# A change to a kernel

A Trainium2 kernel in raw Bass. Each change is traced through the code before it is run; then its result is given, and at the end why.

## The inputs

From the reference program:

~~~python
kernel_name = 'mk_dlrm_tower_d1_rec_r8_b9d384'
~~~

The reference program's inputs, by name, type and shape:

~~~text
dense_ctx: float32 [2048, 16]
ids: int32 [2048, 32]
tbl_0: float32 [1250, 256]
tbl_1: float32 [12500, 256]
tbl_2: float32 [1000, 256]
tbl_3: float32 [1250, 256]
tbl_4: float32 [1000, 256]
tbl_5: float32 [1000, 256]
tbl_6: float32 [1000, 256]
tbl_7: float32 [1250, 256]
tbl_8: float32 [1000, 256]
tbl_9: float32 [1000, 256]
tbl_10: float32 [1250, 256]
tbl_11: float32 [1250, 256]
tbl_12: float32 [12500, 256]
tbl_13: float32 [12500, 256]
tbl_14: float32 [1000, 256]
tbl_15: float32 [12500, 256]
tbl_16: float32 [12500, 256]
tbl_17: float32 [1250, 256]
tbl_18: float32 [1000, 256]
tbl_19: float32 [12500, 256]
tbl_20: float32 [1250, 256]
tbl_21: float32 [12500, 256]
tbl_22: float32 [12500, 256]
tbl_23: float32 [1250, 256]
tbl_24: float32 [1000, 256]
tbl_25: float32 [1250, 256]
tbl_26: float32 [1000, 256]
tbl_27: float32 [1000, 256]
tbl_28: float32 [1250, 256]
tbl_29: float32 [1000, 256]
tbl_30: float32 [1000, 256]
tbl_31: float32 [1250, 256]
W_top1: float32 [512, 512]
b_top1: float32 [512]
W_top2: float32 [512, 256]
b_top2: float32 [256]
W_top3: float32 [256, 1]
~~~

## The kernel

This version passes the check below. Lines that stand in the diff are not repeated here, as marked.

~~~python
from contextlib import ExitStack
import numpy as np
import concourse.bass as bass
import concourse.mybir as mybir
FIELDS = 32
D = 256
P = 128
BATCH = 2048
CONTEXT = 16
HALF = FIELDS // 2
PAIRS = FIELDS * (FIELDS - 1) // 2
CYCLIC = FIELDS * (HALF - 1)
# ... lines 13 to 21 stand in the diff
def pair_order():
    upper = np.zeros((FIELDS, FIELDS), np.int64)
    rows, cols = np.triu_indices(FIELDS, k=1)
    upper[rows, cols] = upper[cols, rows] = np.arange(PAIRS)
    upper = upper[np.ix_(SLOTS, SLOTS)]
    order = [upper[i, (i + k) % FIELDS] for i in range(FIELDS) for k in range(1, HALF)]
    order += [upper[i, i + HALF] for i in range(HALF)]
    order += list(range(PAIRS, PAIRS + CONTEXT))
    return np.array(order)
def dlrm_tower(nc, dense_ctx, ids, small_ids, tables, w1, b1, w2, b2, w3, out):
    fp32 = mybir.dt.float32
    fp32r = mybir.dt.float32r
    int32 = mybir.dt.int32
    ALU = mybir.AluOpType
    ACT = mybir.ActivationFunctionType
    CHUNKS = D // P
    QUADS = P // FIELDS
    GROUPS = P // QUADS
    FEATURES = PAIRS + CONTEXT
    COLS = FIELDS - 1
    KC = FEATURES // P
    M1 = HIDDEN1 // P
    ZROW = FIELDS + HALF
# ... lines 45 to 84 stand in the diff
            return ctx.enter_context(nc.sbuf_tensor(name, shape, dt))
        def psum(name, shape):
            return ctx.enter_context(nc.psum_tensor(name, shape, fp32))
# ... lines 88 to 101 stand in the diff
        w2_sb = sbuf("w2_sb", [P, M1, HIDDEN2])
        w3_sb = sbuf("w3_sb", [P, HIDDEN2])
        b1_sb = sbuf("b1_sb", [P, M1])
        b2_sb = sbuf("b2_sb", [P, HIDDEN2])
        ident = sbuf("ident", [P, P])
# ... lines 107 to 120 stand in the diff
                 w1_sb[0:SP, :, :].rearrange("p k n -> p (k n)").rearrange("p (r d) -> p r d", r=SUB)]
        square = products[:, 0:COLS * ZROW].rearrange("p (i j) -> p i j", j=ZROW)
        diagonal = products[:, :].rearrange("p (i k) -> p i k", k=ZROW + 1)
        row_ids_in = [sem(f"row_ids_in{i}") for i in range(2)]
        ids_across_in = [sem(f"ids_across_in{i}") for i in range(IDS_RING)]
        dense_in = sem("dense_in")
# ... lines 127 to 143 stand in the diff
        gram_done = sem("gram_done")
        unfolded = sem("unfolded")
        wrapped = sem("wrapped")
        picked = sem("picked")
        ft_done = sem("ft_done")
        ft_kept = sem("ft_kept")
        h1_done = sem("h1_done")
        last_h1_done = sem("last_h1_done")
        h1_kept = sem("h1_kept")
        h2_done = sem("h2_done")
        h2_kept = sem("h2_kept")
        y_done = sem("y_done")
        y_turned = sem("y_turned")
        y_kept = sem("y_kept")
# ... lines 158 to 182 stand in the diff
                    sp.wait_ge(low_ready, i - STAGES + 1)
                table = tables[i].rearrange("(p r) d -> p r d", r=SUB)
                sp.dma_start(stage[i % STAGES][0:SP_WIDE, :, :], table[0:SP_WIDE, :, :],
                             ).then_inc(stage_in[i % STAGES], 16)
                sp.dma_start(stage[i % STAGES][SP_WIDE:SP, :, :], table[SP_WIDE:SP, :, :],
                             ).then_inc(stage_in[i % STAGES], 16)
            def load_dense(t):
                if t > 0:
                    sp.wait_ge(ft_done, t)
                sp.dma_start(features[:, PAIRS:FEATURES], dense_ctx[t * P:(t + 1) * P, :]).then_inc(dense_in, 16)
            sp.dma_start(row_ids[:, 0, :], ids[:, 0, :]).then_inc(row_ids_in[0], 16)
            load_ids(0)
            load_table(0)
            load_table(1)
            sp.dma_start(row_ids[:, 1:TILES, :], ids[:, 1:TILES, :]).then_inc(row_ids_in[1], 16)
            for n in range(1, IDS_RING):
# ... lines 199 to 239 stand in the diff
                               base=0, pattern=[[-1, P]], channel_multiplier=1).then_inc(ident_ready, 1)
            pool.iota(row_numbers[:, :], pattern=[[1, SUB]], base=0,
                      channel_multiplier=SUB).then_inc(row_numbers_ready, 1)
            for n in range(len(UNITS)):
                gather(n)
# ... lines 245 to 284 stand in the diff
                    at = g % BANK_GROUPS * COLS
                    for c in range(CHUNKS):
                        for q in range(QUADS):
                            s = q * FIELDS + g
                            last = pe.matmul(gram_ps[q * FIELDS:(q + 1) * FIELDS, g // BANK_GROUPS, at:at + COLS],
                                             turned[:, c, s, :], turned[:, c, s, 0:COLS],
                                             start=(c == 0), stop=(c == CHUNKS - 1))
                if portion == PARTS - 1:
                    last.then_inc(gram_done, 1)
            def turn_features(t):
                pe.wait_ge(picked, t * PICKS + 1)
                if t > 0:
                    pe.wait_ge(y_done, t)
                for c in range(KC):
                    if c == KC - 1:
                        pe.wait_ge(picked, (t + 1) * PICKS)
                        pe.wait_ge(dense_in, (t + 1) * 16)
                    last = pe.transpose(top_ps[:, c * P:(c + 1) * P], features[:, c * P:(c + 1) * P], ident[:, :])
                last.then_inc(ft_done, 1)
            def layer1(t, m):
                if m == 0:
                    pe.wait_ge(ft_kept, t + 1)
                    if t == 0:
                        pe.wait_ge(weights_in, 16 * LOADED)
                bank = last_h1[m] if t == TILES - 1 else top_ps
                for c in range(KC):
                    last = pe.matmul(bank[:, m * P:(m + 1) * P], w1_sb[:, c, m * P:(m + 1) * P],
                                     features_t[:, c, :], start=(c == 0), stop=(c == KC - 1))
                if t == TILES - 1:
                    last.then_inc(last_h1_done, 1)
                elif m == M1 - 1:
                    last.then_inc(h1_done, 1)
            def layer2(t):
                if t < TILES - 1:
                    pe.wait_ge(h1_kept, (t + 1) * M1)
                for c in range(M1):
                    if t == TILES - 1:
                        pe.wait_ge(h1_kept, t * M1 + c + 1)
                    last = pe.matmul((last_h2 if t == TILES - 1 else top_ps)[:, 0:HIDDEN2], hidden1[:, c, :],
                                     w2_sb[:, c, :], start=(c == 0), stop=(c == M1 - 1))
                last.then_inc(h2_done, 1)
            def keep_running(times):
# ... lines 327 to 364 stand in the diff
            layer2(TILES - 1)
            pe.wait_ge(y_done, TILES)
            pe.transpose(top_ps[0:TILES, 0:P], y_sb[:, :], ident[:, :]).then_inc(y_turned, 1)
# ... lines 368 to 395 stand in the diff
                               square[:, FIELDS - HALF + 1:COLS, 0:HALF], ACT.Copy).then_inc(wrapped, 1)
                act.wait_ge(wrapped, t + 1)
                if t > 0:
                    act.wait_ge(ft_done, t)
                else:
                    act.wait_ge(low_ready, SMALL)
                cyclic = features[:, 0:CYCLIC].rearrange("p (i k) -> p i k", i=FIELDS)
                act.activation(cyclic[:, 0:COLS, :], diagonal[:, 0:COLS, 1:HALF], ACT.Copy).then_inc(picked, 1)
                act.activation(cyclic[:, COLS, :], square[:, 0:HALF - 1, COLS], ACT.Copy).then_inc(picked, 1)
                act.activation(features[:, CYCLIC:PAIRS], diagonal[:, 0:HALF, HALF], ACT.Copy).then_inc(picked, 1)
            def keep_features(t):
                act.wait_ge(ft_done, t + 1)
                if t > 0:
                    act.wait_ge(h1_done, t)
                act.activation(features_t, top_ps[:, :].rearrange("p (k s) -> p k s", k=KC),
                               ACT.Copy).then_inc(ft_kept, 1)
            def keep_hidden1(t):
                if t < TILES - 1:
                    act.wait_ge(h1_done, t + 1)
                if t == 0:
                    act.wait_ge(weights_in, 16 * LOADED)
                else:
                    act.wait_ge(h2_done, t)
                for m in range(M1):
                    if t == TILES - 1:
                        act.wait_ge(last_h1_done, m + 1)
# ... lines 422 to 472 stand in the diff
            act.wait_ge(y_turned, 1)
            act.activation(y_rows, top_ps[0:TILES, 0:P], ACT.Copy).then_inc(y_kept, 1)
# ... lines 475 to 488 stand in the diff
                    dve.wait_ge(picked, t * PICKS)
                grams = gram_ps[:, :, 0:BANK_GROUPS * COLS].rearrange("p b (g j) -> p j b g", j=COLS)
                dve.transpose(square[:, 0:COLS, 0:FIELDS], grams).then_inc(unfolded, 1)
            def last_layers(t):
                dve.wait_ge(h2_done, t + 1)
                if t == 0:
                    dve.wait_ge(weights_in, 16 * LOADED)
                else:
                    dve.wait_ge(y_done, t)
                bank = last_h2 if t == TILES - 1 else top_ps
                biased = bank[:, HIDDEN2:2 * HIDDEN2]
                dve.tensor_tensor(biased, bank[:, 0:HIDDEN2], b2_sb[:, :], ALU.add).then_inc(h2_kept, 1)
                dve.wait_ge(h2_kept, t + 1)
                dve.scalar_tensor_tensor(out=weighted, in0=biased, scalar=0.0, in1=w3_sb[:, :],
                                         op0=ALU.max, op1=ALU.mult, accum_out=y_sb[:, t:t + 1]).then_inc(y_done, 1)
            def split_low(i):
# ... lines 505 to 525 stand in the diff
def kernel(**inputs):
    import concourse.bacc as bacc
    from concourse.bass_utils import run_bass_kernel_spmd
    nc = bacc.Bacc("TRN2", target_bir_lowering=False, num_devices=1)
    laid = {name: np.ascontiguousarray(a) for name, a in inputs.items()}
    laid["W_top1"] = np.ascontiguousarray(laid["W_top1"][pair_order()])
    by_slot = laid["ids"][:, SLOTS]
    laid["small_ids"] = np.ascontiguousarray(by_slot[:, :SMALL].T)
    laid["ids"] = np.ascontiguousarray(by_slot.reshape(TILES, P, FIELDS).transpose(1, 0, 2))
    laid["b_top1"] = np.ascontiguousarray(laid["b_top1"].reshape(-1, P).T)
    arrays, aps = {}, {}
    for name, a in laid.items():
        arrays[f"in_{name}"] = a
        aps[name] = nc.dram_tensor(f"in_{name}", a.shape, mybir.dt.from_np(a.dtype), kind="ExternalInput").ap()
    out = nc.dram_tensor("out_y", (BATCH, 1), mybir.dt.float32, kind="ExternalOutput").ap()
    dlrm_tower(nc, aps["dense_ctx"], aps["ids"], aps["small_ids"], [aps[f"tbl_{f}"] for f in SLOTS],
               aps["W_top1"], aps["b_top1"], aps["W_top2"], aps["b_top2"], aps["W_top3"], out)
    r = run_bass_kernel_spmd(nc, [arrays], core_ids=[0])
    return r.results[0]["out_y"]
~~~

## The check

Each version is built for the chip and then run in the instruction-level simulator with its race detector on. The run must end, and the outputs must be finite and agree with the reference within bounds. A version can fail by a data race, a semaphore race, a deadlock, NaN or inf, wrong values, a read of memory that it has not written, or a refusal by the build. The simulator fills memory that was never written with NaN and refuses most reads of bytes that still belong to an earlier tile.

## Change 1, to the kernel above

~~~diff
--- before.py
+++ after.py
@@ -13,9 +13,7 @@
 HIDDEN1 = 512
 HIDDEN2 = 256
 SMALL_ROWS = 1000
-EVEN_FIELDS = [2, 4, 5]
-ODD_FIELDS = [6, 8, 9]
-SMALL_FIELDS = EVEN_FIELDS + ODD_FIELDS
+SMALL_FIELDS = [2, 4, 5, 6, 8, 9, 14]
 SMALL = len(SMALL_FIELDS)
 SLOTS = SMALL_FIELDS + [f for f in range(FIELDS) if f not in SMALL_FIELDS]
 TILES = BATCH // P
@@ -45,40 +43,30 @@
     SUB = 8
     SP = SMALL_ROWS // SUB
     SP_WIDE = SP // 16 * 16
-    EVENS = len(EVEN_FIELDS)
-    PAIRED = [list(range(f, min(f + 2, FIELDS))) for f in range(SMALL, FIELDS, 2)]
-    ODD_PAIRED = [list(range(f, min(f + 2, SMALL))) for f in range(EVENS, SMALL, 2)]
-    UNITS = [(0, unit) for unit in PAIRED + ODD_PAIRED]
-    BEGIN = [0, len(UNITS)]
-    for later in range(1, TILES):
-        UNITS += [(later, unit) for unit in PAIRED]
-        BEGIN.append(len(UNITS))
-    PLACES = 9
-    ACT_UNITS = [0, 2, 6, 9, 12]
-    RING = 4
-    LOOK_AFTER = [3, 7, 11]
-    SPLIT_AFTER = [1, 4, 7, 10, 13]
-    EARLY_AFTER = [3, 4, 5, 6]
-    TURN_FEATURES_AFTER = 6
-    LAYER1_AFTER = 9
+    LOOKED = [3, 5] + [SMALL] * (TILES - 2)
+    U = FIELDS // 2
+    HOMES = (SMALL + 1) // 2
+    PLACES = 8
+    ORDER_FIRST = [4, 5, 6, 7, 2, 3] + list(range(8, U)) + [1, 0]
+    ORDER = [4, 5, 6, 0, 1, 7, 2, 3] + list(range(8, U))
+    UNITS = [(tile, u) for tile in range(TILES) for u in (ORDER if tile else ORDER_FIRST)]
+    ACT_UNITS = [0, 1, 4, 6, 8, 10, 12, 14]
+    RING = 3
+    LOOK_AFTER = [4, 8, 12]
+    SPLIT_AFTER = [1, 4, 7, 10, 13, 15]
+    EARLY_AFTER = [4, 5, 6]
+    TURN_FEATURES_AFTER = 7
+    LAYER1_AFTER = 10
     PARTS = 8
     GPP = GROUPS // PARTS
     BANK_GROUPS = GROUPS // 2
     STAGES = 2
-    IDS_RING = 3
-    OUTS = 4 * CHUNKS
-    LOOKUPS, FIRST = [], {}
-    for step in range(-1, TILES):
-        FIRST[step] = len(LOOKUPS)
-        n = step + 1
-        if step == -1:
-            LOOKUPS += [(f, 0, 2) for f in range(EVENS)]
-        elif n < TILES and n % 2 == 0:
-            LOOKUPS += [(f, n, 2) for f in range(EVENS)]
-        elif n < TILES:
-            LOOKUPS += [(f, n, min(2, TILES - n)) for f in range(EVENS, SMALL)]
-    FIRST[TILES] = len(LOOKUPS)
-    PRODUCTS = CHUNKS * SUB * 2
+    IDS_RING = 4
+    HOTS = 12
+    LOOKUPS, FIRST = [], [0]
+    for tile in range(TILES):
+        LOOKUPS += [(tile, f) for f in range(LOOKED[tile])]
+        FIRST.append(len(LOOKUPS))
     ctx = ExitStack()
     with ctx:
         def sbuf(name, shape, dt=fp32):
@@ -88,14 +76,14 @@
         def sem(name):
             return ctx.enter_context(nc.semaphore(name))
         row_ids = sbuf("row_ids", [P, TILES, FIELDS], int32)
-        ids_across = sbuf("ids_across", [P, IDS_RING, 2 * P], int32)
+        ids_across = sbuf("ids_across", [P, IDS_RING, P], int32)
         row_numbers = sbuf("row_numbers", [SP, SUB], int32)
-        minus_rows = sbuf("minus_rows", [SP, SUB])
-        one_hot = [sbuf(f"one_hot{i}", [SP, SUB, 2 * P], fp32r) for i in range(2)]
+        sub_row = sbuf("sub_row", [SP, SUB])
+        one_hot = sbuf("one_hot", [SP, HOTS, P], fp32r)
         small = sbuf("small", [SP, SMALL, SUB, 2, D], fp32r)
+        home_rows = sbuf("home_rows", [P, HOMES, 2, D])
         rows = sbuf("rows", [P, PLACES, 2, D])
         turned = sbuf("turned", [P, CHUNKS, P, FIELDS])
-        ahead = sbuf("ahead", [P, SMALL, CHUNKS, 2 * P])
         products = sbuf("products", [P, COLS * (ZROW + 1)])
         area = sbuf("area", [P, SUB * D])
         w1_sb = sbuf("w1_sb", [P, KC, HIDDEN1])
@@ -107,14 +95,14 @@
         y_sb = sbuf("y_sb", [P, TILES])
         gram_ps = psum("gram_ps", [P, 2, 512])
         turn_ps = [psum(f"turn_ps{i}", [P, 512]) for i in range(RING)]
-        look_ps = psum("look_ps", [P, 512])
+        look_ps = [psum(f"look_ps{i}", [P, 2, D]) for i in range(2)]
         top_ps = psum("top_ps", [P, KC * P])
         features = area[:, 0:FEATURES]
         features_t = area[:, FEATURES:2 * FEATURES].rearrange("p (k s) -> p k s", k=KC)
         hidden1 = area[:, 2 * FEATURES:3 * FEATURES].rearrange("p (m s) -> p m s", m=M1)
-        last_h1 = [top_ps, look_ps, turn_ps[0], turn_ps[1]]
-        last_h2 = turn_ps[2]
-        spare_ps = turn_ps[3]
+        last_h1 = [top_ps, turn_ps[0], turn_ps[1], turn_ps[2]]
+        last_h2 = look_ps[0].rearrange("p k d -> p (k d)")
+        spare_ps = look_ps[1].rearrange("p k d -> p (k d)")
         weighted = area[:, 3 * FEATURES:3 * FEATURES + HIDDEN2]
         y_rows = area[0:TILES, 0:P]
         stage = [area[0:SP, :].rearrange("p (r d) -> p r d", r=SUB),
@@ -127,17 +115,17 @@
         weights_in = sem("weights_in")
         stage_in = [sem(f"stage_in{i}") for i in range(STAGES)]
         gathered = [sem(f"gathered{i}") for i in range(PLACES)]
+        home_gathered = [sem(f"home_gathered{i}") for i in range(2 * HOMES)]
         row_numbers_ready = sem("row_numbers_ready")
         ident_zero = sem("ident_zero")
         ident_ready = sem("ident_ready")
-        minus_rows_ready = sem("minus_rows_ready")
-        distance_made = sem("distance_made")
+        sub_row_ready = sem("sub_row_ready")
         high_ready = sem("high_ready")
         low_ready = sem("low_ready")
         one_hot_made = sem("one_hot_made")
+        one_hot_used = sem("one_hot_used")
+        high_kept = sem("high_kept")
         looked_up = sem("looked_up")
-        look_kept = sem("look_kept")
-        placed = sem("placed")
         turn_done = sem("turn_done")
         act_kept = sem("act_kept")
         dve_kept = sem("dve_kept")
@@ -158,25 +146,40 @@
         y_out = sem("y_out")
         PICKS = 3
         LOADED = KC + 4
+        def looked(t, f):
+            return f < LOOKED[t]
         def by_act(n):
-            return n - BEGIN[UNITS[n][0]] in ACT_UNITS
+            return n % U in ACT_UNITS
         def n_act_kept(n):
             return sum(by_act(m) for m in range(n + 1))
         def n_dve_kept(n):
             return sum(not by_act(m) for m in range(n + 1))
+        def in_ring(n):
+            return sum(u >= HOMES for _, u in UNITS[:n + 1])
+        def place_of(n):
+            return (in_ring(n) - 1) % PLACES
         def n_gathered(n):
-            return 16 * sum(len(UNITS[m][1]) for m in range(n % PLACES, n + 1, PLACES))
+            return 32 * ((in_ring(n) - 1) // PLACES + 1)
+        def last_in_place(n):
+            t, u = UNITS[n]
+            if u < HOMES:
+                return UNITS.index((t - 1, u)) if t > 0 else None
+            if in_ring(n) <= PLACES:
+                return None
+            return next(m for m in range(n) if UNITS[m][1] >= HOMES and in_ring(m) == in_ring(n) - PLACES)
+        def row_of(n, j):
+            u = UNITS[n][1]
+            return home_rows[:, u, j, :] if u < HOMES else rows[:, place_of(n), j, :]
         def n_ids(n):
             return 16 * (n // IDS_RING + 1)
         block = ctx.enter_context(nc.Block())
         @block.sync
         def _(sp):
             def load_ids(n):
-                f, t, tiles = LOOKUPS[n]
+                t, f = LOOKUPS[n]
                 if n >= IDS_RING:
-                    sp.wait_ge(one_hot_made, n - IDS_RING + 1)
-                sp.dma_start(ids_across[:, n % IDS_RING, 0:tiles * P],
-                             small_ids[f, t * P:(t + tiles) * P].partition_broadcast(P),
+                    sp.wait_ge(one_hot_made, (n - IDS_RING + 1) * SUB)
+                sp.dma_start(ids_across[:, n % IDS_RING, :], small_ids[f, t * P:(t + 1) * P].partition_broadcast(P),
                              ).then_inc(ids_across_in[n % IDS_RING], 16)
             def load_table(i):
                 if i >= STAGES:
@@ -199,41 +202,44 @@
                 load_ids(n)
             load_table(2)
             load_table(3)
-            load_ids(3)
+            load_ids(4)
             load_table(4)
+            load_ids(5)
             load_table(5)
-            load_ids(4)
+            load_ids(6)
+            load_table(6)
             sp.dma_start(w2_sb[:, :, :], w2.rearrange("(k p) n -> p k n", p=P)).then_inc(weights_in, 16)
             sp.dma_start(w3_sb[:, :], w3.rearrange("n a -> (a n)").partition_broadcast(P)).then_inc(weights_in, 16)
             sp.dma_start(b1_sb[:, :], b1).then_inc(weights_in, 16)
             sp.dma_start(b2_sb[:, :], b2.partition_broadcast(P)).then_inc(weights_in, 16)
-            load_ids(5)
             sp.wait_ge(low_ready, SMALL)
             load_dense(0)
             for c in range(KC):
                 sp.dma_start(w1_sb[:, c, :], w1[c * P:(c + 1) * P, :]).then_inc(weights_in, 16)
-            for t in range(TILES):
-                if t + 2 in FIRST:
+            for n in range(FIRST[1] + IDS_RING, FIRST[2]):
+                load_ids(n)
+            for t in range(1, TILES):
+                load_dense(t)
+                if t + 1 < TILES:
                     for n in range(FIRST[t + 1], FIRST[t + 2]):
                         load_ids(n)
-                if t + 1 < TILES:
-                    load_dense(t + 1)
             sp.wait_ge(y_kept, 1)
             sp.dma_start(out.rearrange("(t p) a -> t (p a)", p=P), y_rows).then_inc(y_out, 16)
             sp.wait_ge(y_out, 16)
         @block.gpsimd
         def _(pool):
             def gather(n):
-                t, unit = UNITS[n]
-                if n == 0 or n == BEGIN[1]:
+                t, u = UNITS[n]
+                fields = [f for f in (2 * u, 2 * u + 1) if not looked(t, f)]
+                if n == 0 or n == U:
                     pool.wait_ge(row_ids_in[t], 16)
-                if n >= PLACES:
-                    pool.wait_ge(turn_done, n - PLACES + 1)
-                for j, f in enumerate(unit):
+                if fields and last_in_place(n) is not None:
+                    pool.wait_ge(turn_done, last_in_place(n) + 1)
+                for f in fields:
                     pool.indirect_dma_start(
-                        out=rows[:, n % PLACES, j, :], out_offset=None, in_=tables[f],
+                        out=row_of(n, f % 2), out_offset=None, in_=tables[f],
                         in_offset=bass.IndirectOffsetOnAxis(ap=row_ids[:, t, f:f + 1], axis=0),
-                    ).then_inc(gathered[n % PLACES], 16)
+                    ).then_inc(home_gathered[f] if u < HOMES else gathered[place_of(n)], 16)
             pool.memset(ident[:, :], 0.0).then_inc(ident_zero, 1)
             pool.wait_ge(ident_zero, 1)
             pool.affine_select(out=ident[:, :], in_=ident[:, :], compare_op=ALU.not_equal, fill=1.0,
@@ -245,40 +251,41 @@
         @block.tensor
         def _(pe):
             def turn(n):
-                _, unit = UNITS[n]
-                pe.wait_ge(gathered[n % PLACES], n_gathered(n))
+                t, u = UNITS[n]
+                if u >= HOMES:
+                    pe.wait_ge(gathered[place_of(n)], n_gathered(n))
+                else:
+                    for f in (2 * u, 2 * u + 1):
+                        if looked(t, f):
+                            pe.wait_ge(looked_up, FIRST[t] + f + 1)
+                        else:
+                            pe.wait_ge(home_gathered[f], 16 * sum(not looked(m, f) for m in range(t + 1)))
                 if n >= RING:
                     if by_act(n - RING):
                         pe.wait_ge(act_kept, n_act_kept(n - RING))
                     else:
                         pe.wait_ge(dve_kept, n_dve_kept(n - RING))
                 for c in range(CHUNKS):
-                    for j in range(len(unit)):
-                        at = (c * len(unit) + j) * P
-                        last = pe.transpose(turn_ps[n % RING][:, at:at + P],
-                                            rows[:, n % PLACES, j, c * P:(c + 1) * P], ident[:, :])
+                    for j in range(2):
+                        at = (c * 2 + j) * P
+                        last = pe.transpose(turn_ps[n % RING][:, at:at + P], row_of(n, j)[:, c * P:(c + 1) * P],
+                                            ident[:, :])
                 last.then_inc(turn_done, 1)
-            def look_up(n, first, end):
-                f, _, tiles = LOOKUPS[n]
-                width = tiles * P
-                if first == 0:
-                    pe.wait_ge(one_hot_made, n + 1)
-                    if n < SMALL:
+            def look_up(n, subrows):
+                _, f = LOOKUPS[n]
+                for r in subrows:
+                    if r == 0 and n < FIRST[3]:
                         pe.wait_ge(low_ready, f + 1)
-                    if n > 0:
-                        pe.wait_ge(look_kept, n)
-                for k in range(first, end):
-                    c, r, part = k // (2 * SUB), k // 2 % SUB, k % 2
-                    last = pe.matmul(look_ps[:, c * width:(c + 1) * width],
-                                     small[:, f, r, part, c * P:(c + 1) * P], one_hot[n % 2][:, r, 0:width],
-                                     start=(r == 0 and part == 0), stop=(r == SUB - 1 and part == 1))
-                if end == PRODUCTS:
-                    last.then_inc(looked_up, 1)
+                    if r == 0 and n >= 2:
+                        pe.wait_ge(looked_up, n - 1)
+                    pe.wait_ge(one_hot_made, n * SUB + r + 1)
+                    pe.matmul(look_ps[n % 2][:, :, :].rearrange("p k d -> p (k d)"), one_hot[:, (n * SUB + r) % HOTS, :],
+                              small[:, f, r, :, :].rearrange("p k d -> p (k d)"),
+                              start=(r == 0), stop=(r == SUB - 1)).then_inc(one_hot_used, 1)
             def gram(t, portion):
                 if portion == 0:
-                    pe.wait_ge(act_kept, n_act_kept(BEGIN[t + 1] - 1))
-                    pe.wait_ge(dve_kept, n_dve_kept(BEGIN[t + 1] - 1))
-                    pe.wait_ge(placed, 2 * t + 1)
+                    pe.wait_ge(act_kept, n_act_kept((t + 1) * U - 1))
+                    pe.wait_ge(dve_kept, n_dve_kept((t + 1) * U - 1))
                     if t > 0:
                         pe.wait_ge(unfolded, t)
                 for g in range(portion * GPP, (portion + 1) * GPP):
@@ -327,38 +334,37 @@
                 for _ in range(times):
                     pe.matmul(spare_ps[:, :], ident[:, :], w1_sb[:, 0, :], start=True, stop=True)
             def turn_all(t):
-                for i in range(len(EARLY_AFTER), BEGIN[t + 1] - BEGIN[t]):
-                    turn(BEGIN[t] + i)
+                for i in range(len(EARLY_AFTER), U):
+                    turn(t * U + i)
                     if i == TURN_FEATURES_AFTER:
                         turn_features(t - 1)
                     if LAYER1_AFTER <= i < LAYER1_AFTER + M1:
                         layer1(t - 1, i - LAYER1_AFTER)
             def look_between(t, k):
-                made = FIRST[t + 1] - FIRST[t]
-                for n in range(made):
-                    begin, end = (n * (PARTS + 1) + made - 1) // made, ((n + 1) * (PARTS + 1) + made - 1) // made
-                    if begin <= k < end:
-                        look_up(FIRST[t] + n, PRODUCTS * (k - begin) // (end - begin),
-                                PRODUCTS * (k + 1 - begin) // (end - begin))
+                made = (FIRST[t + 1] - FIRST[t]) * SUB
+                for at in range(made * k // (PARTS + 1), made * (k + 1) // (PARTS + 1)):
+                    look_up(FIRST[t] + at // SUB, [at % SUB])
             pe.wait_ge(ident_ready, 1)
-            for i in range(BEGIN[1]):
+            for i in range(U):
                 turn(i)
                 if i in LOOK_AFTER:
-                    look_up(LOOK_AFTER.index(i), 0, PRODUCTS)
+                    look_up(LOOK_AFTER.index(i), range(SUB))
             for t in range(TILES):
                 if t > 0:
                     turn_all(t)
                 for k in range(PARTS):
-                    look_between(t, k)
+                    if t + 1 < TILES:
+                        look_between(t + 1, k)
                     gram(t, k)
                     if t > 0 and k == 0:
                         layer2(t - 1)
                     if k in EARLY_AFTER and t + 1 < TILES:
-                        turn(BEGIN[t + 1] + EARLY_AFTER.index(k))
+                        turn((t + 1) * U + EARLY_AFTER.index(k))
                     if t == TILES - 1 and k > 0:
                         keep_running(1)
-                look_between(t, PARTS)
-            keep_running(3)
+                if t + 1 < TILES:
+                    look_between(t + 1, PARTS)
+            keep_running(2)
             turn_features(TILES - 1)
             for m in range(M1):
                 layer1(TILES - 1, m)
@@ -368,28 +374,19 @@
         @block.scalar
         def _(act):
             def keep_turned(n):
-                t, unit = UNITS[n]
+                t, u = UNITS[n]
                 act.wait_ge(turn_done, n + 1)
                 if t > 0:
                     act.wait_ge(gram_done, t)
-                f = unit[0]
-                act.activation(turned[:, :, :, f:f + len(unit)],
-                               turn_ps[n % RING][:, 0:CHUNKS * len(unit) * P].rearrange(
-                                   "p (c f s) -> p c s f", c=CHUNKS, f=len(unit)), ACT.Copy).then_inc(act_kept, 1)
-            def keep_looked_up(n):
-                f, _, tiles = LOOKUPS[n]
-                act.wait_ge(looked_up, n + 1)
-                act.activation(ahead[:, f, :, 0:tiles * P],
-                               look_ps[:, 0:CHUNKS * tiles * P].rearrange("p (c s) -> p c s", c=CHUNKS),
-                               ACT.Copy).then_inc(look_kept, 1)
-            def place(t):
-                act.wait_ge(look_kept, FIRST[t])
-                if t > 0:
-                    act.wait_ge(gram_done, t)
-                both = [(slice(0, EVENS), t % 2), (slice(EVENS, SMALL), 1 - t % 2)]
-                for fs, half in both if t > 0 else both[:1]:
-                    act.activation(turned[:, :, :, fs].rearrange("p c s f -> p f c s"),
-                                   ahead[:, fs, :, half * P:(half + 1) * P], ACT.Copy).then_inc(placed, 1)
+                act.activation(turned[:, :, :, 2 * u:2 * u + 2],
+                               turn_ps[n % RING][:, :].rearrange("p (c f s) -> p c s f", c=CHUNKS, f=2),
+                               ACT.Copy).then_inc(act_kept, 1)
+            def keep_high(n):
+                t, f = LOOKUPS[n]
+                act.wait_ge(one_hot_used, (n + 1) * SUB)
+                if t > 0:
+                    act.wait_ge(turn_done, UNITS.index((t - 1, f // 2)) + 1)
+                act.activation(home_rows[:, f // 2, f % 2, :], look_ps[n % 2][:, 0, :], ACT.Copy).then_inc(high_kept, 1)
             def pick(t):
                 act.wait_ge(unfolded, t + 1)
                 act.activation(square[:, FIELDS - HALF + 1:COLS, FIELDS:ZROW],
@@ -422,51 +419,30 @@
                     bank = last_h1[m] if t == TILES - 1 else top_ps
                     act.activation(hidden1[:, m, :], bank[:, m * P:(m + 1) * P], ACT.Relu,
                                    bias=b1_sb[:, m:m + 1]).then_inc(h1_kept, 1)
-            def make_one_hot(n):
-                _, _, tiles = LOOKUPS[n]
-                width = tiles * P
-                act.wait_ge(ids_across_in[n % IDS_RING], n_ids(n))
-                if n >= 2:
-                    act.wait_ge(looked_up, n - 1)
-                for r in range(SUB):
-                    act.activation(one_hot[n % 2][:, r, 0:width], ids_across[0:SP, n % IDS_RING, 0:width], ACT.Abs,
-                                   bias=minus_rows[:, r:r + 1]).then_inc(distance_made, 1)
-                act.wait_ge(distance_made, (n + 1) * SUB)
-                act.activation(one_hot[n % 2][:, :, 0:width], one_hot[n % 2][:, :, 0:width], ACT.Relu,
-                               bias=1.0, scale=-1.0).then_inc(one_hot_made, 1)
             def split_high(i):
                 act.wait_ge(stage_in[i % STAGES], 32 * (i // STAGES + 1))
                 act.activation(small[:, i, :, 0, :], stage[i % STAGES], ACT.Copy).then_inc(high_ready, 1)
             split_high(0)
-            act.wait_ge(minus_rows_ready, 1)
-            make_one_hot(0)
-            for i in range(BEGIN[1]):
+            for i in range(U):
                 if i in ACT_UNITS:
                     keep_turned(i)
                 if i in SPLIT_AFTER:
                     split_high(SPLIT_AFTER.index(i) + 1)
                 if i in LOOK_AFTER:
-                    make_one_hot(LOOK_AFTER.index(i) + 1)
-                    keep_looked_up(LOOK_AFTER.index(i))
-            place(0)
-            for t in range(TILES):
-                if t > 0:
-                    for i in ACT_UNITS[:2]:
-                        keep_turned(BEGIN[t] + i)
-                    if FIRST[t] > FIRST[t - 1]:
-                        keep_looked_up(FIRST[t] - 1)
-                    pick(t - 1)
-                    keep_turned(BEGIN[t] + ACT_UNITS[2])
-                    keep_features(t - 1)
-                    place(t)
-                    for i in ACT_UNITS[3:]:
-                        keep_turned(BEGIN[t] + i)
-                    keep_hidden1(t - 1)
-                for n in range(FIRST[t], FIRST[t + 1]):
-                    if n + 1 < len(LOOKUPS):
-                        make_one_hot(n + 1)
-                    if n < FIRST[t + 1] - 1:
-                        keep_looked_up(n)
+                    keep_high(LOOK_AFTER.index(i))
+            for t in range(1, TILES):
+                for n in range(FIRST[t], FIRST[t + 1] - 1):
+                    keep_high(n)
+                for i in ACT_UNITS[:2]:
+                    keep_turned(t * U + i)
+                keep_high(FIRST[t + 1] - 1)
+                pick(t - 1)
+                for i in ACT_UNITS[2:4]:
+                    keep_turned(t * U + i)
+                keep_features(t - 1)
+                for i in ACT_UNITS[4:]:
+                    keep_turned(t * U + i)
+                keep_hidden1(t - 1)
             pick(TILES - 1)
             keep_features(TILES - 1)
             keep_hidden1(TILES - 1)
@@ -475,14 +451,13 @@
         @block.vector
         def _(dve):
             def keep_turned(n):
-                t, unit = UNITS[n]
+                t, u = UNITS[n]
                 dve.wait_ge(turn_done, n + 1)
                 if t > 0:
                     dve.wait_ge(gram_done, t)
-                f = unit[0]
-                dve.tensor_copy(turned[:, :, :, f:f + len(unit)],
-                                turn_ps[n % RING][:, 0:CHUNKS * len(unit) * P].rearrange(
-                                    "p (c f s) -> p c s f", c=CHUNKS, f=len(unit))).then_inc(dve_kept, 1)
+                dve.tensor_copy(turned[:, :, :, 2 * u:2 * u + 2],
+                                turn_ps[n % RING][:, :].rearrange("p (c f s) -> p c s f", c=CHUNKS, f=2),
+                                ).then_inc(dve_kept, 1)
             def unfold(t):
                 dve.wait_ge(gram_done, t + 1)
                 if t > 0:
@@ -505,21 +480,58 @@
                 dve.wait_ge(high_ready, i + 1)
                 dve.tensor_tensor(small[:, i, :, 1, :], stage[i % STAGES], small[:, i, :, 0, :],
                                   ALU.subtract).then_inc(low_ready, 1)
+            def make_one_hot(n, subrows):
+                if n >= len(LOOKUPS):
+                    return
+                dve.wait_ge(ids_across_in[n % IDS_RING], n_ids(n))
+                for r in subrows:
+                    at = n * SUB + r
+                    if at >= HOTS:
+                        dve.wait_ge(one_hot_used, at - HOTS + 1)
+                    dve.tensor_scalar(one_hot[:, at % HOTS, :], ids_across[0:SP, n % IDS_RING, :],
+                                      sub_row[:, r:r + 1], None, ALU.is_equal).then_inc(one_hot_made, 1)
+            def add_parts(n):
+                _, f = LOOKUPS[n]
+                home = home_rows[:, f // 2, f % 2, :]
+                dve.wait_ge(high_kept, n + 1)
+                dve.tensor_tensor(home, look_ps[n % 2][:, 1, :], home, ALU.add).then_inc(looked_up, 1)
+            early, late = range(HOTS - SUB), range(HOTS - SUB, SUB)
             dve.wait_ge(row_numbers_ready, 1)
-            dve.tensor_scalar(minus_rows[:, :], row_numbers[:, :], -1.0, None, ALU.mult).then_inc(minus_rows_ready, 1)
+            dve.tensor_copy(sub_row[:, :], row_numbers[:, :]).then_inc(sub_row_ready, 1)
+            dve.wait_ge(sub_row_ready, 1)
+            make_one_hot(0, range(SUB))
+            make_one_hot(1, early)
             split_low(0)
-            for i in range(BEGIN[1]):
+            for i in range(U):
                 if i not in ACT_UNITS:
                     keep_turned(i)
                 if i in SPLIT_AFTER:
                     split_low(SPLIT_AFTER.index(i) + 1)
+                if i in LOOK_AFTER:
+                    n = LOOK_AFTER.index(i)
+                    make_one_hot(n + 1, late)
+                    make_one_hot(n + 2, early)
+                    add_parts(n)
             for t in range(TILES):
                 if t > 0:
                     unfold(t - 1)
-                    for n in range(BEGIN[t], BEGIN[t + 1]):
-                        if not by_act(n):
-                            keep_turned(n)
-                if t > 0:
+                    mine = [t * U + i for i in range(U) if i not in ACT_UNITS]
+                    for n in mine[:2]:
+                        keep_turned(n)
+                    add_parts(FIRST[t + 1] - 1)
+                    for n in mine[2:]:
+                        keep_turned(n)
+                    make_one_hot(FIRST[t + 1], range(SUB))
+                    make_one_hot(FIRST[t + 1] + 1, early)
+                if t + 1 < TILES:
+                    for n in range(FIRST[t + 1], FIRST[t + 2] - 1):
+                        make_one_hot(n + 1, late)
+                        if n < FIRST[t + 2] - 2:
+                            make_one_hot(n + 2, early)
+                        add_parts(n)
+                        if t > 0 and n == FIRST[t + 1]:
+                            last_layers(t - 1)
+                else:
                     last_layers(t - 1)
             unfold(TILES - 1)
             last_layers(TILES - 1)
~~~

### Trace

1. The diff, hunk by hunk.
- Constants: seven small fields (14 is new), one list.
- Schedule: `UNITS` becomes (tile, u) pairs over `ORDER_FIRST`/`ORDER`; `PLACES` 8, `RING` 3, `IDS_RING` 4, `HOTS` 12; `LOOKED = [3, 5, 7, ...]`; `FIRST` = 0, 3, 8, 15, ..., 106.
- Buffers: `ahead` and `minus_rows` go; `home_rows` and `sub_row` arrive; `one_hot` and `ids_across` shrink; `small` grows to 7.
- PSUM: `turn_ps` 3 banks, `look_ps` 2; the aliases `last_h1`, `last_h2`, `spare_ps` move.
- - Semaphores: `home_gathered`, `one_hot_used`, `high_kept`, `sub_row_ready` new; `placed`, `look_kept`, `distance_made`, `minus_rows_ready` gone.
- Helpers `in_ring`, `place_of`, `last_in_place`, `row_of`.
- SP: load order. Pool: gathers of fields not looked up.
- PE: `turn`, `look_up` with `one_hot` stationary, interleaving.
- ACT: `keep_high` replaces `keep_looked_up` and `place`, and `make_one_hot` goes. DVE: `make_one_hot`, `add_parts`, `last_layers` moved.

2. Space. PSUM: `gram_ps` 2, `turn_ps` 3, `look_ps` 2, `top_ps` 1 (512 fp32): 8 banks, exactly full. SBUF bytes per partition: row_ids 2048, ids_across 2048, row_numbers and sub_row 64, one_hot 6144, small 114688, home_rows 8192, rows 16384, turned 32768, products 31*49*4 = 6076, area 8192, w1 8192, w2 4096, w3 1024, b1 16, b2 1024, ident 512, y 64. The sum is 211532. The Trainium skill's SBUF page gives about 208 KiB usable, 212992. The earlier version totals 212556 by the same count, so this one is 1024 bytes smaller.

3. Operands. `dve.tensor_scalar(one_hot[...], ids_across[...], sub_row[:, r:r + 1], None, ALU.is_equal)`: int32 stream, fp32 pointer scalar, fp32r output in SBUF, at most 999 so exact. The lookup matmul has K=125, M=128, N=512, one bank. `add_parts` has one PSUM input, one SBUF input, and writes in place at the same address. `home_rows` is fp32, as `rows` is, for the transpose with `ident`. All legal. The values are hi from columns 0..255 plus lo from 256..511, added in fp32; the product with a one-hot keeps each part.

4. Ring of `rows`. Units 4..15 use it, 12 per tile. Tile 0: positions 0..3 take places 0..3, units 2 and 3 are home, units 8..11 take places 4..7, unit 12 (position 10) has `in_ring` 9, place 0, and waits `turn_done` 1. `n_gathered` = 32*((9-1)//8+1) = 64, the second pair of gathers. Each reuse waits for the turn, which waited for the earlier gathers, so no increments of two uses mix.

5. Home rows. Could a lookup overwrite a row still being transposed? `keep_high` waits `turn_done >= UNITS.index((t - 1, f // 2)) + 1`. For n=3 (tile 1, field 0) that is position 15, value 16. Field 7 is gathered every tile after `last_in_place`, the earlier turn of unit 3; PE waits 16*(t+1). Fields 5 and 6 at tile 1 are gathered, and from tile 2 are written by ACT after that turn. At tile 0 field 2 is looked up and field 3 gathered, unit 1 at position 14 waiting on both. Every byte has a writer first.

6. One-hot slots. `at` rises 0, 1, ... without a gap: make(0) gives 0..7, make(1, early) 8..11, after position 4 12..15 and 16..19. Slot at%12 was used by at-12, and the wait is `one_hot_used >= at - 11`. For at=12 that is 1. Middle tile with F=15: all of F, early of F+1 (124..127..131 region: 8*16=128..131), then late 132..135 wait 121..124, which PE supplies at k=0 (0..5 of 56). Final: `make_one_hot(106)` returns at once. The order holds.

7. Lookup banks. Lookup n waits `looked_up >= n - 1`, so lookup n-2 has been added. ACT reads after `one_hot_used >= (n+1)*8`; DVE reads after `high_kept`. ACT and DVE never meet in a bank.

8. Is there a cycle in tile 0? SP: `load_ids(4)` needs made 8; `load_table(4)` low 3; `load_ids(5)` made 16 (after position 4); `load_table(5)` low 4; `load_ids(6)` made 24 (after position 8); `load_table(6)` low 5 (after position 10). DVE make(4, early) at position 12 needs ids 4, already issued behind low 2. `split_low(6)` after position 15 needs table 6, also reachable. Turn(14) needs `looked_up` 3: add_parts(2) after position 12, needing lookup 2 and keep_high(2), both before it. No cycle.

9. Later tiles. Tile 1: PE does early positions 0..2 in gram 0; position 3 needs `looked_up` 5, position 4 needs 7, both from the tile 0 loop (add_parts 3..6). Position 6 needs 8: add_parts(7) follows DVE positions 2 and 3; its `high_kept` 8 follows ACT positions 0 and 1. Position 7 needs ACT position 4, which follows `pick`, which needs only `unfold`. `turn_features` runs after position 7; `keep_features` after ACT position 6; layer1 after position 10. DVE `last_layers(t-1)` waits `h2_done`, from `layer2` at k=0, which needs `keep_hidden1(t-1)`; that waits nothing from DVE newer than the preceding tile. SP: `load_dense(1)` waits `ft_done` 1, then ids 8..14; make(8) comes after position 15, so after that. `load_ids(14)` needs made 88, lookup 10, inside tile 1. Closed.

10. The tail. t=15: `else: last_layers(14)`, then 15 after the loop, so each tile once. `keep_running` writes `look_ps[1]`; the last lookup 105 is odd, and position 7 of tile 15 waits `looked_up` 106, before gram 15. `last_h2` is `look_ps[0]`, whose lookup 104 is covered too. `turn_ps[0..2]` as `last_h1` follow gram's waits on both kept counters. `load_dense(0)` and the w1 loads overwrite the stages after `low_ready` 7.

11. `look_ps[0].rearrange(...)` is called on a tensor rather than a slice; nothing printed forbids it. Table 14 is printed with 1000 rows; the list is plainly chosen for it, and the `ids` layout follows `SLOTS`, as does `pair_order`.

12. Weighing: no wait is short and no cycle appears. The riskiest new access is ACT's write of `home_rows` for the next tile, closed by `act.wait_ge(turn_done, UNITS.index((t - 1, f // 2)) + 1)`. What stays open is `look_ps[0].rearrange(...)` on a tensor. A pass is forecast.

Verdict before the run: it passes the check (chance of passing: 84 in 100).

### Result

The version passed the check. It also gave the right result on a Trainium2 chip.

## Why change 1 passed

A near version deadlocked:

~~~text
DeadlockException: Deadlock detected!
simulate(): machine quiescent with 13 timeline(s) still parked — deadlock:
  Core 0: PE waits for DVE, DVE waits for PE.
  Core 0: PE is stuck at I-2778 (Matmult, kernel.py:282): one_hot_made (Sem132) is 116 and must be >= 117. DVE I-11144 (TensorScalarPtr, kernel.py:491) would add 1, but comes 16 instructions after I-11120, where DVE is stuck; 675 more instructions would add to it.
  Core 0: DVE is stuck at I-11120 (EventSemaphore, just before kernel.py:458): turn_done (Sem136) is 35 and must be >= 36. PE I-2791 (Matmult, kernel.py:271) would add 1, but comes 8 instructions after I-2778, where PE is stuck; 220 more instructions would add to it.
[cut]
~~~

From that version to this one:

~~~diff
--- before.py
+++ after.py
@@ -522,5 +522,5 @@
                     for n in mine[2:]:
                         keep_turned(n)
-                    make_one_hot(FIRST[t + 1], late)
+                    make_one_hot(FIRST[t + 1], range(SUB))
                     make_one_hot(FIRST[t + 1] + 1, early)
                 if t + 1 < TILES:
~~~

The version holds because each `one_hot` sub-row is made exactly once, in order, before the lookup that waits for it. The count could most easily break at a tile boundary. In the DVE loop the early part of lookup n + 2 is made only under `if n < FIRST[t + 2] - 2:`, so nothing has made any sub-row of the next tile's first lookup. The line `make_one_hot(FIRST[t + 1], range(SUB))` makes all eight.

The near version made only `late`, four of eight. The shortfall starts with lookup 8 (`FIRST[2]`) at t = 1. PE waits for `n * SUB + r + 1`, so the value 117 is lookup 14, r = 4, the last lookup of tile 2. By then `one_hot_made` had been fed 116 increments, four short of 120. DVE had already gone on to `keep_turned` for unit index 35 (tile 2, position 3), which needs `turn_done` 36. PE would turn that only after finishing lookup 14. Each waits for the other, as the message says.

The rule comes from the code: increments of `one_hot_made` must total what the waits count. The message confirms it. The checked version passed in the simulator and gave the right result on a chip.

The trace in hindsight. Step 6 decided it: "all of F, early of F+1" is what keeps `at` without a gap, though it does not name the guard that leaves F unmade in the loop.

Step 9 is false in "`pick`, which needs only `unfold`". The printed `pick` also waits for `wrapped`, and for `ft_done` t, or at t = 0 for `low_ready` SMALL, which is 7. These come from ACT itself or from earlier work, so no cycle follows. Its claim that `keep_hidden1(t-1)` "waits nothing from DVE newer than the preceding tile" holds only for its direct waits: `h1_done` follows `layer1` inside `turn_all(t)`, where the turn of position 12 waits for DVE's `keep_turned` of position 9 of the same tile. That `keep_turned` stands before `last_layers(t - 1)` in DVE's order, so again no cycle follows.

The space sums in step 2 (211532, and 212556 before) recount correctly.

Step 11 left one thing open: the `rearrange` on `look_ps[0]`. The result settles it, and shows that treating table 14 as a 1000-row table gives right values.

To carry over. When a producer is split into early and late parts that run ahead across loop iterations, count its increments at each boundary, where a guard stops the run-ahead, against the consumer's absolute wait values.
